# A change to a kernel

A Trainium2 kernel in raw Bass. Each change is traced through the code before it is run; then its result is given, and at the end why.

## The inputs

From the reference program:

~~~python
kernel_name = 'mk_flamingo_gated_d1_seqx_r4_0e9701'
~~~

The reference program's inputs, by name, type and shape:

~~~text
x: float32 [8, 256, 256]
ctx_1024: float32 [8, 256, 256]
mask_BxSxS2_ik1: int32 [8, 256, 256]
g_xattn: float32 [1]
g_ffn: float32 [1]
L0_xattn_Wq: float32 [256, 256]
L0_xattn_bq: float32 [256]
L0_xattn_Wk: float32 [256, 256]
L0_xattn_bk: float32 [256]
L0_xattn_Wv: float32 [256, 256]
L0_xattn_bv: float32 [256]
L0_xattn_ln_gamma: float32 [256]
L0_xattn_ln_beta: float32 [256]
L0_ffn_wqkv: float32 [2, 256, 1536]
L0_ffn_q_scale: float32 [2, 64]
L0_ffn_k_scale: float32 [2, 64]
L0_ffn_wo: float32 [2, 512, 256]
L0_ffn_ln_g: float32 [2, 256]
L0_ffn_ln_b: float32 [2, 256]
L0_ffn_w1: float32 [2, 256, 1364]
L0_ffn_b1: float32 [2, 1364]
L0_ffn_w2: float32 [2, 682, 256]
L0_ffn_b2: float32 [2, 256]
~~~

## The kernel

This version passes the check below. Parts that the changes do not touch are left out, as marked.

~~~python
from contextlib import ExitStack
import concourse.bass as bass
from concourse import mybir
P = 128
F32 = mybir.dt.float32
F32R = mybir.dt.float32r
I32 = mybir.dt.int32
ALU = mybir.AluOpType
ACT = mybir.ActivationFunctionType
AX = mybir.AxisListType
NEG = -1.0e30
LN_EPS = 1e-5
L2_EPS2 = 1e-24
HEADS, DH = 8, 64
QK_SCALE = 8.0
FMAX_DMA = 16
def wait(eng, semaphore, value):
    if isinstance(value, int) and value <= 0:
        return
    eng.wait_ge(semaphore, value)
def wait_apart(eng, passed, *waits):
    for semaphore, value in waits:
# ... lines 23 to 29 stand in the diff
    DEPTH = wqkv.shape[0]
    INNER = HEADS * DH
    PAIRS = HEADS // 2
    HID = w2.shape[1]
    HC = (HID + P - 1) // P
    HT = HID - (HC - 1) * P
    hrows = [P] * (HC - 1) + [HT]
    STEPS = DEPTH * NB
    XSCALE = float(D) ** -0.5
    YTC = S + 3
    NS = 3
# ... lines 41 to 44 left out
    with st:
        def sb(name, shape, dt=F32):
            return st.enter_context(nc.sbuf_tensor(name, shape, dt))
        def sem(name):
            return st.enter_context(nc.semaphore(name))
        wqkv_hl = [sb(f"wqkv_{n}", [P, KC, 3 * INNER], F32R) for n in ("hi", "lo")]
        wo_hl = [sb(f"wo_{n}", [P, PAIRS, D], F32R) for n in ("hi", "lo")]
# ... lines 52 to 57 stand in the diff
        tc_sb = [sb(f"tc_sb{l}", [P, T, 2, DH]) for l in range(DEPTH)]
        ts_sb = [sb(f"ts_sb{l}", [P, T, 2, DH]) for l in range(DEPTH)]
        bqk = sb("bqk", [P, 2, KC])
        bv_bc = sb("bv_bc", [P, D])
        gam_bc = sb("gam_bc", [P, D])
        bet_bc = sb("bet_bc", [P, D])
        b2_bc = [sb(f"b2_bc{l}", [P, D]) for l in range(DEPTH)]
        lgb = sb("lgb", [P, DEPTH, 2, KC])
        b1_sb = sb("b1_sb", [P, DEPTH, 2, HC])
# ... lines 67 to 81 left out
        wqkv_raw, wo_raw, w1_raw, w2_raw = (
# ... lines 83 to 94 left out
        sqb = sb("sqb", [P, 2 * INNER])
# ... lines 96 to 99 left out
        qz = sb("qz", [P, HEADS, S])
        kT = sb("kT", [P, PAIRS, S])
        vz = sb("vz", [P, T, PAIRS, 3, DH])
        sm = sb("sm", [P, NS, 3 * P])
        pr = sb("pr", [P, NS, 3 * P])
        pT = sb("pT", [P, 2, 3 * P])
# ... lines 106 to 120 stand in the diff
            return ps[:, i, :]
        def halves(i):
            return ps[:, i, :].rearrange("p (t n) -> p t n", t=2)
# ... lines 124 to 129 stand in the diff
            sem(n) for n in ("x_loaded", "c_loaded", "m_loaded", "xres_loaded"))
        xmid_stored, y_stored = sem("xmid_stored"), sem("y_stored")
        stats, var, eps_add, rstd_done = (
            [sem(f"{n}_{k}") for k in ("x", "ctx", "mid")] for n in ("stats", "var", "eps", "rstd"))
        (xn_done, c_tr, xn_tr, cT_done, xnT_done, k_mm, q_mm, v_mm, kT_x, qT_x,
         v_x, s_mm, mb_done, smax, nbx, exp_x, rlx, p_tr, pT_x, ctx_mm, xc_done, tn_done, tg_done,
         xmid_done, xrb_done, y_done_x) = (sem(n) for n in (
# ... lines 137 to 150 stand in the diff
             "gl_done", "u_done", "xb_done", "dn_mm", "yo_done", "res_done"))
        block = st.enter_context(nc.Block())
        def rows(ap):
            return ap.rearrange("(t p) d -> p t d", p=P)
        def flat(t):
# ... lines 156 to 195 left out
        def _(sp):
# ... lines 197 to 202 left out
            sp.dma_start(ident[:], ident_in).then_inc(ident_loaded, 16)
# ... lines 204 to 207 left out
            load_m(0)
            small = [(bqk[:, 0, :], bq.rearrange("(m p) -> p m", p=P)),
                     (bqk[:, 1, :], bk.rearrange("(m p) -> p m", p=P)),
                     (bv_bc[:], bv.partition_broadcast(P)),
                     (gam_bc[:], ln_gamma.partition_broadcast(P)),
# ... lines 213 to 219 stand in the diff
                          (qks[:, l, DH:2 * DH], k_scale[l, :].partition_broadcast(P)),
                          (lgb[:, l, 0, :], ln_g[l, :].rearrange("(k p) -> p k", p=P)),
                          (lgb[:, l, 1, :], ln_b[l, :].rearrange("(k p) -> p k", p=P))]
                for half in range(2):
                    o = half * HID
                    small += [(b1_sb[:, l, half, 0:HC - 1],
                               b1[l, o:o + HID - HT].rearrange("(c p) -> p c", p=P)),
                              (b1_sb[0:HT, l, half, HC - 1:HC],
# ... lines 228 to 231 left out
            def load_layer(l, first):
                wqkv_to, wo_to, w1_to, w2_to = raws(l)
                if first:
                    sp.dma_start(wqkv_to, wqkv[l].rearrange("(k p) n -> p k n", p=P)).then_inc(wa_in, 16)
                    sp.dma_start(wo_to, wo[l].rearrange("(k p) n -> p k n", p=P)).then_inc(wa_in, 16)
                else:
                    sp.dma_start(w1_to, w1[l].rearrange("(k p) n -> p k n", p=P)).then_inc(wb_in, 16)
# ... lines 239 to 267 left out
            def step(s, la, lf):
# ... lines 269 to 275 left out
                if la is not None:
                    wait(sp, x1_done, s)
                    sp.dma_start(flat(y_res), ystream[s]).then_inc(yres_in, 16)
                    if not (isinstance(s, int) and s == STEPS - 1):
                        wait(sp, y_tr, s + 1)
                        if la == 0:
                            wait(sp, res_stored, 16 * f)
                        else:
                            sp.wait_ge(res_stored, 16 * (s + 2 - NB))
                        sp.dma_start(flat(y_next), ystream[s + 1]).then_inc(ynext_in, 16)
                if lf == 1:
                    sp.wait_ge(res_done, f)
                    sp.dma_start(arena[:, XTILES + 2, :], xmid[f - NB]).then_inc(xm_in, 16)
                if lf is not None:
# ... lines 290 to 303 stand in the diff
        def _(pe):
            mm = nc.tensor.matmul
            def transpose_rows(src, b):
                for k in range(KC):
                    for t in range(T):
                        last = nc.tensor.transpose(bank(b)[:, k * S + t * P:k * S + t * P + P],
                                                   src[:, t, k * P:(k + 1) * P], ident[:])
                return last
            def split_product(out, lhsT, rhs, start, stop):
                for i, (a, b) in enumerate(((0, 0), (0, 1), (1, 0))):
                    last = mm(out, lhsT(a), rhs(b), start=(start and i == 0), stop=(stop and i == 2))
                return last
            pe.wait_ge(ident_loaded, 16)
            def project_T(w, src, b, done):
                for m in range(KC):
                    for k in range(KC):
                        last = mm(bank(b)[:, m * S:(m + 1) * S], w[:, k, m * P:(m + 1) * P],
                                  src[:, k, :], start=(k == 0), stop=(k == KC - 1))
                last.then_inc(done, 1)
            def turn(b, project, finish, ahead):
                if project:
# ... lines 325 to 336 left out
                    for t in range(T):
                        for k in range(KC):
                            last = mm(bank(4)[:, t * D:(t + 1) * D], cT[:, k, t * P:(t + 1) * P],
                                      wv_sb[:, k, :], start=(k == 0), stop=(k == KC - 1))
                    last.then_inc(v_mm, 1)
                if finish:
                    pe.wait_ge(exp_x, T * b)
                    wait(pe, pT_x, b - 1)
                    for kt in range(T):
                        for qt in range(T):
                            last = nc.tensor.transpose(bank(6)[:, kt * S + qt * P:kt * S + qt * P + P],
# ... lines 348 to 353 left out
                if finish:
# ... lines 355 to 357 left out
                    for qt in range(T):
                        for kt in range(T):
                            last = mm(bank(7)[:, qt * D:(qt + 1) * D], xpT[:, kt, qt * P:(qt + 1) * P],
                                      xv[:, kt, :], start=(kt == 0), stop=(kt == T - 1))
                    last.then_inc(ctx_mm, 1)
                if project:
                    pe.wait_ge(kT_x, KC * (b + 1))
                    pe.wait_ge(qT_x, KC * (b + 1))
                    wait(pe, smax, T * b)
                    for qt in range(T):
                        for k in range(KC):
                            last = mm(bank(5)[:, qt * S:(qt + 1) * S], xqT[:, k, qt * P:(qt + 1) * P],
                                      xkT[:, k, :], start=(k == 0), stop=(k == KC - 1))
                    last.then_inc(s_mm, 1)
            run_x(pe, turn)
# ... lines 373 to 387 stand in the diff
                            else:
                                pe.wait_ge(v_done, T * s + t)
                        if t == 0 and isinstance(s, int) and s in (0, NB):
                            pe.wait_ge(w_ready, PIECES * la + j + 1)
                        o = bank(i + j) if j < 2 else bank(2)
                        for k in range(KC):
                            c0 = k * YTC - k + t * P
                            last = split_product(o, lambda a: yT[a][:, c0:c0 + P],
                                                 lambda a: wqkv_hl[a][:, k, j * INNER:(j + 1) * INNER],
                                                 k == 0, k == KC - 1)
                        if j:
                            last.then_inc((None, qk_mm, v_mm2)[j], 1)
# ... lines 400 to 407 stand in the diff
                    else:
                        pe.wait_ge(u_raw, HC * f + c - 1)
                    for half in range(2):
                        o = half * HID + c * P
                        for k in range(KC):
                            last = split_product(ps[0:r, i, half * S:(half + 1) * S],
                                                 lambda a: w1_hl[a][:, k, o:o + r], lambda a: hT[a][:, k, :],
                                                 k == 0, k == KC - 1)
                    last.then_inc(up_mm, 1)
                def tr_heads(t):
                    i = 0 if t == 0 else 3
                    pe.wait_ge(sq_done, T * s + t + 1)
                    for j in range(2):
                        pe.wait_ge((sum_done, ks_done)[j], T * s + t + 1)
                        for c in range(PAIRS):
                            last = nc.tensor.transpose(bank(i + j)[:, c * P:(c + 1) * P],
# ... lines 424 to 426 left out
                def scores(h):
                    b = bank(h % NS)
                    if h >= NS:
                        pe.wait_ge(mx_done, T * (HEADS * s + h - NS + 1))
                    mm(b[:, 0:P], qz[:, h, 0:P], kT[:, h // 2, 0:P], start=True, stop=True)
                    mm(b[:, P:3 * P], qz[:, h, P:S], kT[:, h // 2, :], start=True, stop=True)\
                        .then_inc(s_mm2, 1)
# ... lines 434 to 441 left out
                def weighted(h):
# ... lines 443 to 445 left out
                    if j == 0:
                        if pair < 2:
                            if lf is not None:
                                pe.wait_ge(u_done, HC * s)
# ... lines 450 to 452 left out
                    mm(b[:, 0:S], v[0], pT[:, h % 2, P:3 * P], start=(j == 0), stop=False)
                    mm(b[:, P:S], v[1], pT[:, h % 2, 0:P], start=False, stop=(j == 1)).then_inc(pv_mm, 1)
                def down(n):
                    t, c = n // HC, n % HC
                    if n == 0:
                        pe.wait_ge(u_done, HC * s)
                    last = split_product(bank(7)[:, t * D:(t + 1) * D], lambda a: u[a][:, c, t * P:(t + 1) * P],
# ... lines 460 to 473 stand in the diff
                    tr_heads(0)
                if F:
                    up(2)
                    up(3)
                if A:
                    tr_heads(1)
                if F:
                    for c in range(4, HC):
                        up(c)
                if A:
                    pe.wait_ge(q_done, 2 * T * (s + 1))
                    pe.wait_ge(k_done, T * (s + 1))
                    pe.wait_ge(v_done, T * (s + 1))
                    for h in range(NS):
                        scores(h)
# ... lines 489 to 502 stand in the diff
                        pe.wait_ge(ynext_in, 16 * (s + 2))
                        pe.wait_ge(mx_done, T * HEADS * (s + 1))
                        transpose_rows(y_next, 0).then_inc(y_tr, 1)
                if F:
                    while n < T * HC:
                        down(n)
                        n += 1
                if A:
                    pe.wait_ge(o_done, PAIRS * (s + 1))
                    if isinstance(s, int) and s in (0, NB):
                        pe.wait_ge(w_ready, PIECES * la + FIRST)
                    for t in range(T):
                        for c in range(PAIRS):
                            last = split_product(bank(2)[:, t * D:(t + 1) * D],
# ... lines 517 to 522 stand in the diff
            A = nc.scalar.activation
            act.wait_ge(cst_in, 16 * 7)
            A(tg[:], g_in[:], ACT.Tanh).then_inc(tanh_done, 1)
            def high_parts(l, first):
# ... lines 527 to 532 stand in the diff
                def projected(i):
                    mm_done, done, dst, j = ((k_mm, kT_x, xkT, 1), (q_mm, qT_x, xqT, 0))[i]
                    act.wait_ge(mm_done, b + 1)
                    wait(act, s_mm, b)
                    for m in range(KC):
                        A(dst[:, m, :], halves(2 + i)[:, m, :], ACT.Identity,
                          bias=bqk[:, j, m:m + 1]).then_inc(done, 1)
                if project:
                    act.wait_ge(c_tr, b + 1)
                    wait(act, v_mm, b)
                    A(cT, halves(0), ACT.Copy).then_inc(cT_done, 1)
                    act.wait_ge(xn_tr, b + 1)
                    wait(act, q_mm, b)
                    A(xnT, halves(1), ACT.Copy).then_inc(xnT_done, 1)
# ... lines 547 to 565 left out
            def step(s, la, lf):
                f = s - 1
                def squares(t):
                    act.wait_ge(qk_mm, T * s + t + 1)
                    wait(act, ss_done, T * s + t)
                    i = 0 if t == 0 else 3
                    A(sqb[:].rearrange("p (a n) -> p a n", a=2), ps[:, i:i + 2, :], ACT.Square)\
                        .then_inc(sq_done, 1)
                def values(t):
                    act.wait_ge(v_mm2, T * s + t + 1)
                    wait(act, pv_mm, HEADS * s)
                    A(vz[:, t, :, 0:3:2, :], bank(2).rearrange("p (a j d) -> p a j d", a=PAIRS, j=2),
                      ACT.Copy).then_inc(v_done, 1)
                def gelu(c):
# ... lines 580 to 582 left out
                    A(gl[0:r, c % 2, :], ps[0:r, 5 + c % 2, S:2 * S], ACT.Gelu,
                      bias=b1_sb[0:r, lf, 1, c:c + 1]).then_inc(gl_done, 1)
                def heads_T(t):
# ... lines 586 to 595 left out
                    A(kT[:, :, t * P:(t + 1) * P], bank(i + 1).rearrange("p (c n) -> p c n", c=PAIRS),
                      ACT.Copy).then_inc(k_done, 1)
                def exps(h):
                    act.wait_ge(nb_done, HEADS * s + h + 1)
                    if h >= NS:
                        act.wait_ge(pt_tr, HEADS * s + h - NS + 1)
                    wait(act, rl_done, HEADS * s)
                    for t, (a, b) in enumerate(((0, P), (P, 3 * P))):
                        A(pr[:, h % NS, a:b], sm[:, h % NS, a:b], ACT.Exp, bias=nb[:, h, t:t + 1],
                          scale=rn8[:, t, h:h + 1], accum_out=ls[:, h, t:t + 1]).then_inc(e_done, 1)
                def probs_T(h):
                    act.wait_ge(pt_tr, HEADS * s + h + 1)
                    wait(act, pv_mm, HEADS * s + h - 1)
                    A(pT[:, h % 2, :], bank(3 + h % 2)[:, 0:3 * P], ACT.Copy).then_inc(pT_done, 1)
                def heads_out(pair):
                    act.wait_ge(pv_mm, HEADS * s + 2 * pair + 2)
                    wait(act, wo_mm, s)
                    A(oT[0][:, pair, :], bank(5 + pair % 2)[:, 0:S], ACT.Copy).then_inc(o_high, 1)
# ... lines 614 to 628 stand in the diff
                    heads_T(0)
                if lf is not None:
                    gelu(2)
                    gelu(3)
                if la is not None:
                    heads_T(1)
                if lf is not None:
# ... lines 636 to 653 left out
        def _(dve):
            V = nc.vector
            for part in yT:
                V.memset(part[:].bitcast(F32), 0.0).then_inc(zeros_set, 1)
            V.memset(qz[:], 0.0).then_inc(zeros_set, 1)
# ... lines 659 to 665 stand in the diff
            def statistics(kind, n, values):
                for t in range(T):
                    V.bn_stats(xst[:, kind, t, :], values[:, t, :]).then_inc(stats[kind], 1)
                for t in range(T):
                    wait_apart(dve, dve_passed, (stats[kind], T * n + t + 1))
                    V.bn_aggr(xmv[:, kind, t, :], xst[:, kind, t, :]).then_inc(var[kind], 1)
            def normalised(kind, n, dst, src, done):
                dve.wait_ge(rstd_done[kind], n + 1)
                for t in range(T):
                    V.tensor_scalar(dst[:, t, :], src[:, t, :], xmv[:, kind, t, 0:1], xrs[:, kind, t:t + 1],
                                    ALU.subtract, ALU.mult).then_inc(done, 1)
            def turn(b, project, finish, ahead):
                if project:
                    dve.wait_ge(m_loaded, 16 * (b + 1))
                    wait(dve, smax, T * b)
                    V.tensor_scalar(mbias, m_in, 0, NEG, ALU.is_equal, ALU.mult).then_inc(mb_done, 1)
# ... lines 682 to 711 left out
                if project:
                    wait_apart(dve, dve_passed, (s_mm, b + 1),
                                               (mb_done, b + 1),
                                               (exp_x, T * b))
                    for t in range(T):
                        V.tensor_tensor_reduce(xs[:, t, :], halves(5)[:, t, :], mbias[:, t, :], 1.0, NEG,
                                               ALU.add, ALU.max, xmx[:, t:t + 1]).then_inc(smax, 1)
                    dve.wait_ge(smax, T * (b + 1))
                    V.tensor_scalar(xnb[:], xmx[:], -XSCALE, None, ALU.mult).then_inc(nbx, 1)
# ... lines 721 to 723 left out
                if project:
                    dve.wait_ge(exp_x, T * (b + 1))
                    wait(dve, xc_done, T * b)
                    V.reciprocal(xrl[:], xl[:]).then_inc(rlx, 1)
            def low_parts(l, first):
# ... lines 729 to 734 stand in the diff
                V.tensor_tensor(lo, halves(0), hi.bitcast(F32), ALU.subtract).then_inc(yT_done, 1)
            dve.wait_ge(x_loaded, 16)
            statistics(0, 0, x_in)
            normalised(0, 0, xn, x_in, xn_done)
            dve.wait_ge(cst_in, 16 * 7)
            dve.wait_ge(tanh_done, 1)
            V.tensor_scalar(gam_bc[:], gam_bc[:], tg[:, 0:1], None, ALU.mult).then_inc(prep_done, 1)
            V.tensor_scalar(bet_bc[:], bet_bc[:], tg[:, 0:1], None, ALU.mult).then_inc(prep_done, 1)
            dve.wait_ge(prep_done, 2)
            run_x(dve, turn, lambda: low_parts(0, True))
            dve.wait_ge(cst2_in, CONSTS)
            H = DH // 2
            for l in range(DEPTH):
                sc = qks[:, l, :].rearrange("p (a d) -> p a d", a=2).unsqueeze(1).to_broadcast([P, T, 2, DH])
                cos, sin = (rtab[:, :, i, :].rearrange("p t (a d) -> p t a d", a=2) for i in range(2))
                V.tensor_tensor(tc_sb[l][:], cos, sc, ALU.mult).then_inc(prep_done, 1)
                V.tensor_tensor(ts_sb[l][:, :, :, 0:H], sin[:, :, :, 0:H], sc[:, :, :, H:DH],
                                ALU.mult).then_inc(prep_done, 1)
# ... lines 753 to 757 left out
            def step(s, la, lf):
                f = s - 1
                def norms(t):
                    dve.wait_ge(sq_done, T * s + t + 1)
                    wait(dve, rn_done, T * (s - 1) + t + 1 if not isinstance(s, int) or s else 0)
                    V.tensor_reduce(ss[:, t, :], sqb[:].rearrange("p (h d) -> p h d", d=DH), AX.X,
                                    ALU.add).then_inc(ss_done, 1)
                def rotate(t):
                    i = 0 if t == 0 else 3
                    wait(dve, qk_tr, 2 * (T * (s - 1) + t + 1) if not isinstance(s, int) or s else 0)
                    wait(dve, sum_done, T * s + t)
                    qk = ps[:, i:i + 2, :].rearrange("p a (h d) -> p a h d", d=DH)
                    a1, a2 = (b.rearrange("p (a h d) -> p a h d", a=2, d=DH) for b in (t1[:, t, :], t2))
                    tc = tc_sb[la][:, t].unsqueeze(2).to_broadcast([P, 2, HEADS, DH])
                    ts = ts_sb[la][:, t].unsqueeze(2).to_broadcast([P, 2, HEADS, DH])
                    V.tensor_tensor(a1, qk, tc, ALU.mult)
                    V.tensor_tensor(a2[:, :, :, 0:H], qk[:, :, :, H:DH], ts[:, :, :, 0:H], ALU.mult)
                    V.tensor_tensor(a2[:, :, :, H:DH], qk[:, :, :, 0:H], ts[:, :, :, H:DH], ALU.mult)\
                        .then_inc(rot_done, 1)
                def add_rotated(t):
                    dve.wait_ge(rot_done, T * s + t + 1)
                    V.tensor_tensor(t1[:, t, :], t1[:, t, :], t2, ALU.add).then_inc(sum_done, 1)
                def scale_keys(t):
                    dve.wait_ge(sum_done, T * s + t + 1)
                    dve.wait_ge(rn_done, T * s + t + 1)
                    kh = t1[:, t, INNER:2 * INNER].rearrange("p (h d) -> p h d", d=DH)
# ... lines 784 to 797 stand in the diff
                    wait(dve, u_done, HC * f + c - 1)
                    r = hrows[c]
                    full = u_full[0:r, c % 2, :]
                    V.scalar_tensor_tensor(full, ps[0:r, 5 + c % 2, 0:S], b1_sb[0:r, lf, 0, c:c + 1],
                                           gl[0:r, c % 2, :], ALU.add, ALU.mult).then_inc(u_raw, 1)
                    dve.wait_ge(u_raw, HC * f + c + 1)
                    V.tensor_copy(u[0][0:r, c, :], full).then_inc(u_high, 1)
                def low_oT(pair):
                    dve.wait_ge(o_high, PAIRS * s + pair + 1)
                    V.tensor_tensor(oT[1][:, pair, :], bank(5 + pair % 2)[:, 0:S],
                                    oT[0][:, pair, :].bitcast(F32), ALU.subtract).then_inc(o_done, 1)
                def row_max(h):
                    wait_apart(dve, dve_passed, (s_mm2, HEADS * s + h + 1),
                               (e_done, T * (HEADS * s + max(0, h - NS + 1))),
                               (nb_done, HEADS * s))
                    for t, (a, b) in enumerate(((0, P), (P, 3 * P))):
                        V.tensor_tensor_reduce(sm[:, h % NS, a:b], bank(h % NS)[:, a:b], wmask[:, a:b], 1.0,
                                               NEG, ALU.add, ALU.max, mx[:, h, t:t + 1]).then_inc(mx_done, 1)
                    dve.wait_ge(mx_done, T * (HEADS * s + h + 1))
                    dve.wait_ge(rn8_done, 2 * T * (s + 1))
                    V.tensor_tensor(nb[:, h, :], mx[:, h, :], nrn8[:, :, h], ALU.mult).then_inc(nb_done, 1)
                def row_sum(h):
                    dve.wait_ge(e_done, T * (HEADS * s + h + 1))
# ... lines 821 to 856 stand in the diff
                    scale_keys(1)
                if F:
                    for c in range(2, HC):
                        gated(c)
# ... lines 861 to 868 stand in the diff
                            low_oT((h - 4) // 2)
                    low_oT(PAIRS - 2)
                    low_oT(PAIRS - 1)
                    if not (isinstance(s, int) and s == STEPS - 1):
                        low_yT(s + 2)
                if F:
                    dve.wait_ge(dn_mm, s)
                    dve.wait_ge(xb_done, s)
                    wait(dve, res_stored, 16 * f)
                    V.tensor_tensor(yo, halves(7), x1b, ALU.add).then_inc(yo_done if lf else res_done, 1)
                    if lf == 1:
                        dve.wait_ge(yo_done, s - NB)
                        dve.wait_ge(xm_in, 16 * (s - NB))
                        V.scalar_tensor_tensor(yo, yo, tg[:, 1:2], xm_res,
                                               ALU.mult, ALU.add).then_inc(res_done, 1)
# ... lines 884 to 893 stand in the diff
        def _(pool):
            G = nc.gpsimd
            pool.wait_ge(zeros_set, ZEROS)
            def rstd(var, dst, a, b, after_a):
                G.tensor_scalar(dst, var, LN_EPS, 1.0, ALU.add, ALU.mult).then_inc(a, 1)
# ... lines 899 to 917 left out
            def step(s, la, lf):
# ... lines 919 to 936 left out
                def normalise(h):
                    wait_apart(pool, pool_passed, (rl_done, HEADS * s + h + 1))
                    for t, (a, b) in enumerate(((0, P), (P, 3 * P))):
                        G.tensor_scalar(pr[:, h % NS, a:b], pr[:, h % NS, a:b], rl[:, h, t:t + 1], 1.0,
                                        ALU.mult, ALU.mult).then_inc(pn_done, 1)
                if lf is not None:
                    wait_apart(pool, pool_passed, (hbn, T * s),
# ... lines 944 to 947 left out
                if lf is not None:
                    pool.wait_ge(x1_done, s)
                    wait(pool, res_done, f)
                    G.tensor_tensor(x1b, x1[:], b2_bc[lf][:].unsqueeze(1).to_broadcast([P, T, D]),
                                    ALU.add).then_inc(xb_done, 1)
                if la is not None:
                    inverse_norms(1)
                if lf is not None:
                    for c in range(HC):
                        low_u(c)
                if la is not None:
# ... lines 959 to 966 stand in the diff
    inv = (np.float32(1.0) / np.float32(10000.0) ** (half / np.float32(DH))).astype(np.float32)
    t = np.arange(S, dtype=np.float32)
    fr = t[:, None] * inv[None, :]
    base = (half + np.float32(0.4 * DH)) / np.float32(1.4 * DH)
    power = (t - S // 2) / np.float32(64)
    sc = base[None, :].astype(np.float64) ** power[:, None].astype(np.float64)
    cos, sin = np.cos(fr.astype(np.float64)), np.sin(fr.astype(np.float64))
    def both(a, b):
        return np.concatenate([a, b], axis=1)
    tab = np.stack([both(both(cos * sc, cos * sc), both(cos / sc, cos / sc)),
                    both(both(-sin * sc, sin * sc), both(-sin / sc, sin / sc))], axis=1)
    tab = tab.reshape(S // P, P, 2, 2 * DH).transpose(1, 0, 2, 3)
# ... lines 979 to 985 stand in the diff
        'L0_ffn_b1', 'L0_ffn_w2', 'L0_ffn_b2']
def kernel(**inputs):
    import numpy as np
# ... lines 989 to 996 stand in the diff
    out = nc.dram_tensor("out", arrays['x'].shape, F32, kind="ExternalOutput").ap()
    build(nc, *args, out)
    r = run_bass_kernel_spmd(nc, [arrays], core_ids=[0])
    return r.results[0]["out"]
~~~

## The check

Each version is built for the chip and then run in the instruction-level simulator with its race detector on. The run must end, and the outputs must be finite and agree with the reference within bounds. A version can fail by a data race, a semaphore race, a deadlock, NaN or inf, wrong values, a read of memory that it has not written, or a refusal by the build. The simulator fills memory that was never written with NaN and refuses most reads of bytes that still belong to an earlier tile.

## Change 1, to the kernel above

~~~diff
--- before.py
+++ after.py
@@ -23,7 +23,7 @@
         wait(eng, semaphore, value)
     eng.sem_inc(passed, 1)
 def build(nc, x, ctx_in, mask, g_xattn, g_ffn, Wq, bq, Wk, bk, Wv, bv, ln_gamma, ln_beta,
-          wqkv, q_scale, k_scale, wo, ln_g, ln_b, w1, b1, w2, b2, rot_tab, win_mask, ident_in, out):
+          wqkv, q_scale, k_scale, wo, ln_g, ln_b, w1, b1, w2, b2, rot_tab, win_mask, ident_in, shift_in, out):
     NB, S, D = x.shape
     T = S // P
     KC = D // P
@@ -52,6 +52,7 @@
         w1_hl = [sb(f"w1_{n}", [P, KC, 2 * HID], F32R) for n in ("hi", "lo")]
         w2_hl = [sb(f"w2_{n}", [P, HC, D], F32R) for n in ("hi", "lo")]
         ident = sb("ident", [P, P])
+        shift = sb("shift", [P, 2 * P])
         wmask = sb("wmask", [P, 3 * P])
         rtab = sb("rtab", [P, T, 2, 2 * DH])
         qks = sb("qks", [P, DEPTH, 2 * DH])
@@ -106,15 +107,13 @@
         mx, nb, ls, rl = (sb(n, [P, HEADS, T]) for n in ("mx", "nb", "ls", "rl"))
         oT = [sb(f"oT_{n}", [P, PAIRS, S], F32R) for n in ("hi", "lo")]
         x1 = sb("x1", [P, T, D])
-        hb = sb("hb", [P, T, D])
-        hst = sb("hst", [P, T, 6])
+        hst = sb("hst", [P, T, 2, 6])
         hmv = sb("hmv", [P, T, 2])
         hrs = sb("hrs", [P, T])
         hn = sb("hn", [P, T, D])
-        hT_full = hn[:].rearrange("p t d -> p (t d)").rearrange("p (k n) -> p k n", k=KC)
         hT = [sb(f"hT_{n}", [P, KC, S], F32R) for n in ("hi", "lo")]
         gl = sb("gl", [P, 2, S])
-        u_full = sqb[:, 0:2 * S].rearrange("p (i n) -> p i n", i=2)
+        u_full = sb("u_full", [P, 2, S])
         u = [sb(f"u_{n}", [P, HC, S], F32R) for n in ("hi", "lo")]
         ps = st.enter_context(nc.psum_tensor("ps", [P, 8, 512], F32))
         def bank(i):
@@ -124,6 +123,7 @@
         ident_loaded, wx_in, cst_in, cst2_in, wa_in, wb_in = (
             sem(n) for n in ("ident_loaded", "wx_in", "cst_in", "cst2_in", "wa_in", "wb_in"))
         w_high, w_ready = sem("w_high"), sem("w_ready")
+        b1_mm, b1_done, w1_scaled = sem("b1_mm"), sem("b1_done"), sem("w1_scaled")
         zeros_set, tanh_done, prep_done = sem("zeros_set"), sem("tanh_done"), sem("prep_done")
         dve_passed, pool_passed = sem("dve_passed"), sem("pool_passed")
         x_loaded, c_loaded, m_loaded, xres_loaded = (
@@ -137,14 +137,14 @@
              "xn_done", "c_tr", "xn_tr", "cT_done", "xnT_done", "k_mm", "q_mm",
              "v_mm", "kT_x", "qT_x", "v_x", "s_mm", "mb_done", "smax", "nbx", "exp_x", "rlx", "p_tr",
              "pT_x", "ctx_mm", "xc_done", "tn_done", "tg_done", "xmid_done", "xrb_done", "y_done_x"))
-        ynext_in, yres_in, xm_in, h_in, res_stored = (
-            sem(n) for n in ("ynext_in", "yres_in", "xm_in", "h_in", "res_stored"))
-        (y_tr, yT_high, yT_done, qk_mm, v_mm2, sq_done, ss_done, ssc_done, rn_done, rn8_done, rot_done, sum_done,
-         ks_done, v_done, o_high, hT_high, hT_aff, u_raw, u_high, qk_tr, q_done, k_done, s_mm2, mx_done, nb_done, e_done, rl_done,
+        ynext_in, yres_in, xm_in, res_stored = (
+            sem(n) for n in ("ynext_in", "yres_in", "xm_in", "res_stored"))
+        (y_tr, sh_mm, yT_high, yT_done, qk_mm, v_mm2, sq_done, ss_done, ssc_done, rn_done, rn8_done, rot_done, sum_done,
+         ks_done, v_done, o_high, hT_high, u_raw, u_high, qk_tr, q_done, k_done, s_mm2, mx_done, nb_done, e_done, rl_done,
          pn_done, pt_tr, pT_done, pv_mm, o_done, wo_mm, x1_done, hbn_a, hbn, heps, hrstd, hn_done, h_tr,
          hT_done, up_mm, gl_done, u_done, xb_done, dn_mm, yo_done, res_done) = (sem(n) for n in (
-             "y_tr", "yT_high", "yT_done", "qk_mm", "v_mm2", "sq_done", "ss_done", "ssc_done", "rn_done",
-             "rn8_done", "rot_done", "sum_done", "ks_done", "v_done", "o_high", "hT_high", "hT_aff", "u_raw",
+             "y_tr", "sh_mm", "yT_high", "yT_done", "qk_mm", "v_mm2", "sq_done", "ss_done", "ssc_done", "rn_done",
+             "rn8_done", "rot_done", "sum_done", "ks_done", "v_done", "o_high", "hT_high", "u_raw",
              "u_high", "qk_tr", "q_done", "k_done", "s_mm2",
              "mx_done", "nb_done", "e_done", "rl_done", "pn_done", "pt_tr", "pT_done", "pv_mm", "o_done",
              "wo_mm", "x1_done", "hbn_a", "hbn", "heps", "hrstd", "hn_done", "h_tr", "hT_done", "up_mm",
@@ -213,7 +213,7 @@
                      (bet_bc[:], ln_beta.partition_broadcast(P)),
                      (g_in[:, 0:1], g_xattn.partition_broadcast(P)),
                      (g_in[:, 1:2], g_ffn.partition_broadcast(P)),
-                     (wmask[:], win_mask), (rtab[:], rot_tab)]
+                     (shift[:], shift_in), (wmask[:], win_mask), (rtab[:], rot_tab)]
             for l in range(DEPTH):
                 small += [(b2_bc[l][:], b2[l, :].partition_broadcast(P)),
                           (qks[:, l, 0:DH], q_scale[l, :].partition_broadcast(P)),
@@ -290,14 +290,6 @@
                     sp.wait_ge(res_done, s)
                     sp.dma_start(rows(out[f - NB]) if lf else ystream[f + NB].rearrange("p (t d) -> p t d", t=T),
                                  yo).then_inc(res_stored, 16)
-                if la is not None:
-                    sp.wait_ge(x1_done, s + 1)
-                    wait(sp, hn_done, s)
-                    sp.dma_start(hb[:, :, 0:P], x1[:, :, 0:P]).then_inc(h_in, 16)
-                    a = P - 16
-                    sp.dma_start(hb[1:a + 1, :, P:D], x1[0:a, :, P:D]).then_inc(h_in, 16)
-                    sp.dma_start(hb[a + 1:P, :, P:D], x1[a:P - 1, :, P:D]).then_inc(h_in, 16)
-                    sp.dma_start(hb[0:1, 1, P:D], x1[P - 1:P, 0, P:D]).then_inc(h_in, 16)
             run_steps(sp, step)
             sp.wait_ge(res_stored, 16 * STEPS)
         @block.tensor
@@ -373,15 +365,26 @@
             pe.wait_ge(zeros_set, ZEROS)
             pe.wait_ge(ynext_in, 16)
             transpose_rows(y_next, 0).then_inc(y_tr, 1)
+            def bias_products(l):
+                pe.wait_ge(wb_in, 48 * (l + 1))
+                wait(pe, res_done, NB * l)
+                for c in range(HC):
+                    for half in range(2):
+                        o = half * HID + c * P
+                        for k in range(KC):
+                            last = mm(ps[0:hrows[c], 7, half * HC + c:half * HC + c + 1],
+                                      w1_raw[:, k, o:o + hrows[c]], lgb[:, l, 1, k:k + 1],
+                                      start=(k == 0), stop=(k == KC - 1))
+                last.then_inc(b1_mm, 1)
             def step(s, la, lf):
                 f = s - 1
-                def project(t):
+                def project(t, parts):
                     i = 0 if t == 0 else 3
-                    if t == 0:
+                    if t == 0 and 0 in parts:
                         pe.wait_ge(yT_done, s + 1)
-                    else:
+                    elif 0 in parts:
                         wait(pe, pT_done, HEADS * s)
-                    for j in range(3):
+                    for j in parts:
                         if j == 2:
                             if t == 0:
                                 wait(pe, x1_done, s)
@@ -400,8 +403,8 @@
                 def up(c):
                     i, r = 5 + c % 2, hrows[c]
                     if c == 0:
-                        pe.wait_ge(hT_done, KC * s)
-                        if isinstance(s, int) and s in (1, NB + 1):
+                        pe.wait_ge(hT_done, s)
+                        if lf == 1 or (isinstance(s, int) and s == 1):
                             pe.wait_ge(w_ready, PIECES * (lf + 1))
                     if c < 2:
                         pe.wait_ge(o_done, PAIRS * s)
@@ -460,14 +463,29 @@
                                          lambda a: w2_hl[a][:, c, :], c == 0, c == HC - 1)
                     if n == T * HC - 1:
                         last.then_inc(dn_mm, 1)
+                def shift_rows():
+                    pe.wait_ge(x1_done, s)
+                    wait(pe, res_done, f)
+                    if lf == 1 or (isinstance(s, int) and s == 1):
+                        pe.wait_ge(b1_done, 2 * (lf + 1))
+                    o = bank(7)[:, 0:T * P].rearrange("p (t n) -> p t n", t=T)
+                    mm(o[:, 0, :], shift[:, 0:P], x1[:, 0, P:D], start=True, stop=True)
+                    mm(o[:, 1, :], shift[:, 0:P], x1[:, 1, P:D], start=True, stop=False)
+                    mm(o[:, 1, :], shift[:, P:2 * P], x1[:, 0, P:D], start=False, stop=True).then_inc(sh_mm, 1)
                 A, F = la is not None, lf is not None
                 if A:
-                    project(0)
-                    project(1)
+                    project(0, (0, 1))
+                if F:
+                    shift_rows()
+                if A:
+                    project(0, (2,))
+                    project(1, (0, 1))
                 if F:
                     pe.wait_ge(hn_done, s)
-                    wait(pe, res_done, f)
                     transpose_rows(hn, 7).then_inc(h_tr, 1)
+                if A:
+                    project(1, (2,))
+                if F:
                     up(0)
                     up(1)
                 if A:
@@ -489,14 +507,14 @@
                 n = 0
                 if A:
                     for h in range(HEADS + 1):
+                        if h + NS < HEADS:
+                            scores(h + NS)
                         if h < HEADS:
                             tr_probs(h)
                         if F:
                             while n * (HEADS + 2) < T * HC * (h + 1):
                                 down(n)
                                 n += 1
-                        if h + NS < HEADS:
-                            scores(h + NS)
                         if h:
                             weighted(h - 1)
                     if not (isinstance(s, int) and s == STEPS - 1):
@@ -517,6 +535,8 @@
                                                  lambda a: oT[a][:, c, t * P:(t + 1) * P],
                                                  lambda a: wo_hl[a][:, c, :], c == 0, c == PAIRS - 1)
                     last.then_inc(wo_mm, 1)
+                if isinstance(s, int) and s in (0, NB):
+                    bias_products(la)
             run_steps(pe, step)
         @block.scalar
         def _(act):
@@ -527,6 +547,8 @@
                 act.wait_ge(wa_in if first else wb_in, 16 * (2 if first else 3) * (l + 1))
                 if l:
                     act.wait_ge(wo_mm if first else dn_mm, NB)
+                if not first:
+                    act.wait_ge(w1_scaled, KC * (l + 1))
                 for full, high, low in pieces(l, first):
                     A(high, full, ACT.Copy).then_inc(w_high, 1)
             def turn(b, project, finish, ahead):
@@ -614,15 +636,16 @@
                 if isinstance(s, int) and s == NB:
                     high_parts(1, True)
                 if la is not None:
-                    for t in range(T):
-                        squares(t)
-                        values(t)
+                    squares(0)
+                    values(0)
                 if lf is not None:
                     act.wait_ge(h_tr, s)
                     wait(act, up_mm, HC * f)
-                    for k in range(KC):
-                        A(hT[0][:, k, :], halves(7)[:, k, :], ACT.Identity, scale=lgb[:, lf, 0, k:k + 1],
-                          bias=lgb[:, lf, 1, k:k + 1]).then_inc(hT_high, 1)
+                    A(hT[0][:], halves(7), ACT.Copy).then_inc(hT_high, 1)
+                if la is not None:
+                    squares(1)
+                    values(1)
+                if lf is not None:
                     gelu(0)
                     gelu(1)
                 if la is not None:
@@ -659,7 +682,6 @@
             V.memset(vz[:], 0.0).then_inc(zeros_set, 1)
             for part in u:
                 V.memset(part[:].bitcast(F32), 0.0).then_inc(zeros_set, 1)
-            V.memset(hb[:], 0.0).then_inc(zeros_set, 1)
             V.memset(nhalf[:], -0.5).then_inc(zeros_set, 1)
             for part in w2_hl:
                 V.memset(part[:, HC - 1, :].bitcast(F32), 0.0).then_inc(zeros_set, 1)
@@ -729,6 +751,17 @@
                 for i, (full, high, low) in enumerate(pieces(l, first)):
                     dve.wait_ge(w_high, PIECES * l + (0 if first else FIRST) + i + 1)
                     V.tensor_tensor(low, full, high.bitcast(F32), ALU.subtract).then_inc(w_ready, 1)
+            def fold_affine(l):
+                dve.wait_ge(b1_mm, l + 1)
+                sums = ps[:, 7, 0:2 * HC].rearrange("p (h c) -> p h c", h=2)
+                for r, c in ((P, slice(0, HC - 1)), (HT, slice(HC - 1, HC))):
+                    V.tensor_tensor(b1_sb[0:r, l, :, c], b1_sb[0:r, l, :, c], sums[0:r, :, c],
+                                    ALU.add).then_inc(b1_done, 1)
+                for k in range(KC):
+                    V.tensor_scalar(w1_raw[:, k, :], w1_raw[:, k, :], lgb[:, l, 0, k:k + 1], None,
+                                    ALU.mult).then_inc(w1_scaled, 1)
+                dve.wait_ge(b1_done, 2 * (l + 1))
+                dve.wait_ge(w1_scaled, KC * (l + 1))
             def low_yT(n):
                 dve.wait_ge(yT_high, n)
                 hi, lo = (p[:].rearrange("p (k c) -> p k c", c=YTC)[:, :, 0:S] for p in yT)
@@ -784,14 +817,8 @@
                     rk = rn[:, t, HEADS:2 * HEADS].unsqueeze(2).to_broadcast([P, HEADS, DH])
                     V.tensor_tensor(kh, kh, rk, ALU.mult).then_inc(ks_done, 1)
                 def low_hT():
-                    dve.wait_ge(hT_high, KC * s)
-                    for k in range(KC):
-                        V.tensor_scalar(hT_full[:, k, :], halves(7)[:, k, :], lgb[:, lf, 0, k:k + 1],
-                                        lgb[:, lf, 1, k:k + 1], ALU.mult, ALU.add).then_inc(hT_aff, 1)
-                    for k in range(KC):
-                        dve.wait_ge(hT_aff, KC * f + k + 1)
-                        V.tensor_tensor(hT[1][:, k, :], hT_full[:, k, :], hT[0][:, k, :].bitcast(F32),
-                                        ALU.subtract).then_inc(hT_done, 1)
+                    dve.wait_ge(hT_high, s)
+                    V.tensor_tensor(hT[1][:], halves(7), hT[0][:].bitcast(F32), ALU.subtract).then_inc(hT_done, 1)
                 def gated(c):
                     dve.wait_ge(gl_done, HC * f + c + 1)
                     wait(dve, dn_mm, f)
@@ -821,36 +848,46 @@
                     wait(dve, pn_done, T * HEADS * s)
                     V.reciprocal(rl[:, h, :], ls[:, h, :]).then_inc(rl_done, 1)
                 A, F = la is not None, lf is not None
-                if F:
-                    dve.wait_ge(h_in, 64 * s)
+                def shifted_halves(t):
+                    return (x1[:, t, 0:P], bank(7)[:, t * P:(t + 1) * P])
+                def row_statistics():
+                    dve.wait_ge(sh_mm, s)
                     for t in range(T):
-                        V.bn_stats(hst[:, t, :], hb[:, t, :]).then_inc(hbn_a, 1)
+                        for i, half in enumerate(shifted_halves(t)):
+                            V.bn_stats(hst[:, t, i, :], half).then_inc(hbn_a, 1)
                     wait(dve, heps, f)
                     for t in range(T):
-                        wait_apart(dve, dve_passed, (hbn_a, T * f + t + 1))
-                        V.bn_aggr(hmv[:, t, :], hst[:, t, :]).then_inc(hbn, 1)
-                if isinstance(s, int) and s == NB:
-                    low_parts(1, True)
-                if A:
-                    norms(0)
-                    rotate(0)
-                if F:
+                        wait_apart(dve, dve_passed, (hbn_a, 2 * (T * f + t + 1)))
+                        V.bn_aggr(hmv[:, t, :], hst[:, t, :, :]).then_inc(hbn, 1)
+                def normalise_rows():
                     dve.wait_ge(hrstd, s)
                     wait(dve, h_tr, f)
                     for t in range(T):
-                        last = V.tensor_scalar(hn[:, t, :], hb[:, t, :], hmv[:, t, 0:1], hrs[:, t:t + 1],
-                                               ALU.subtract, ALU.mult)
+                        for i, half in enumerate(shifted_halves(t)):
+                            last = V.tensor_scalar(hn[:, t, i * P:(i + 1) * P], half, hmv[:, t, 0:1],
+                                                   hrs[:, t:t + 1], ALU.subtract, ALU.mult)
                     last.then_inc(hn_done, 1)
+                if isinstance(s, int) and s == NB:
+                    low_parts(1, True)
+                if F:
+                    row_statistics()
+                if A:
+                    norms(0)
+                if F:
+                    normalise_rows()
+                if A:
+                    rotate(0)
+                if F:
+                    low_hT()
                 if A:
                     add_rotated(0)
                     norms(1)
                     scale_keys(0)
                 if F:
-                    low_hT()
+                    gated(0)
                 if A:
                     rotate(1)
                 if F:
-                    gated(0)
                     gated(1)
                 if A:
                     add_rotated(1)
@@ -861,8 +898,10 @@
                 if A:
                     for h in range(NS):
                         row_max(h)
+                    row_sum(0)
                     for h in range(HEADS):
-                        row_sum(h)
+                        if h + 1 < HEADS:
+                            row_sum(h + 1)
                         if h + NS < HEADS:
                             row_max(h + NS)
                         if h >= 4 and h % 2 == 0:
@@ -884,10 +923,11 @@
                 if A:
                     dve.wait_ge(wo_mm, s + 1)
                     dve.wait_ge(yres_in, 16 * (s + 1))
-                    wait(dve, h_in, 64 * s)
+                    wait(dve, hn_done, s)
                     wait(dve, xb_done, s)
                     V.tensor_tensor(x1[:], halves(2), y_res[:], ALU.add).then_inc(x1_done, 1)
                 if isinstance(s, int) and s in (0, NB):
+                    fold_affine(la)
                     low_parts(la, False)
             run_steps(dve, step)
         @block.gpsimd
@@ -959,8 +999,8 @@
                     for h in range(HEADS):
                         normalise(h)
             run_steps(pool, step)
-CONSTS = 16 * 20
-ZEROS = 8 + 2
+CONSTS = 16 * 21
+ZEROS = 7 + 2
 def host_tables(S):
     import numpy as np
     half = np.arange(0, DH, 2, dtype=np.float32)
@@ -979,7 +1019,8 @@
     i, j = np.arange(P)[:, None], np.arange(P)[None, :]
     own, prev = np.where(j <= i, 0.0, NEG), np.where(j >= i, 0.0, NEG)
     return (np.ascontiguousarray(tab, np.float32),
-            np.concatenate([own, prev, own], axis=1).astype(np.float32), np.eye(P, dtype=np.float32))
+            np.concatenate([own, prev, own], axis=1).astype(np.float32), np.eye(P, dtype=np.float32),
+            np.eye(P, 2 * P, 1, dtype=np.float32))
 _INS = ['x', 'ctx_1024', 'mask_BxSxS2_ik1', 'g_xattn', 'g_ffn', 'L0_xattn_Wq', 'L0_xattn_bq', 'L0_xattn_Wk',
         'L0_xattn_bk', 'L0_xattn_Wv', 'L0_xattn_bv', 'L0_xattn_ln_gamma', 'L0_xattn_ln_beta', 'L0_ffn_wqkv',
         'L0_ffn_q_scale', 'L0_ffn_k_scale', 'L0_ffn_wo', 'L0_ffn_ln_g', 'L0_ffn_ln_b', 'L0_ffn_w1',
@@ -989,8 +1030,8 @@
     import concourse.bacc as bacc
     from concourse.bass_utils import run_bass_kernel_spmd
     arrays = {n: np.ascontiguousarray(inputs[n]) for n in _INS}
-    tab, win, eye = host_tables(arrays['x'].shape[1])
-    arrays.update(rot_tab=tab, win_mask=win, identity=eye)
+    tab, win, eye, down = host_tables(arrays['x'].shape[1])
+    arrays.update(rot_tab=tab, win_mask=win, identity=eye, row_shift=down)
     nc = bacc.Bacc("TRN2", target_bir_lowering=False, num_devices=1)
     args = [nc.dram_tensor(n, a.shape, mybir.dt.from_np(a.dtype), kind="ExternalInput").ap()
             for n, a in arrays.items()]
~~~

### Trace

Step 1, hunks in order.
- Signature: adds `shift_in`. SBUF: adds `shift` [P,256]; `hb` and `hT_full` go; `hst` becomes [P,T,2,6]; `u_full` gets its own buffer instead of a view of `sqb`.
- Semaphores: adds `b1_mm`, `b1_done`, `w1_scaled`, `sh_mm`; drops `h_in`, `hT_aff`.
- SP: one more constant DMA; the four `hb` DMAs go, with waits on `x1_done` and `hn_done`.
- PE: `bias_products` (bank 7), `project(t, parts)`, `up` waits `hT_done` s, `shift_rows` (bank 7), transposes moved, `scores(h + NS)` before `tr_probs(h)`.
- ACT: `w1_scaled` wait; squares/values split around one copy into `hT[0]`.
- DVE: one memset less, `fold_affine`, one-instruction `low_hT`, statistics from `x1` and bank 7, new order, `row_sum` one head ahead, x1 guard on `hn_done`.
- Host: `CONSTS` 21, `ZEROS` 9, `np.eye(P, 2 * P, 1)`.

Step 2, shift arithmetic. T=2 and KC=2. `shift[i,i+1]=1`. A matmul gives `lhsT.T @ rhs`, so `shift[:, 0:P]` puts x1 row m-1 in row m and zero in row 0. The second half has its only one at [127,128], so x1[127, t=0] goes to row 0 of t=1. That equals the removed `hb` DMAs, with the memset zero at t=0 row 0. For t=1, `start=True, stop=False` then `start=False, stop=True`; the t=1 start clears the bank's bits after the t=0 group is complete, so nothing is lost.

Step 3, constants. `small` begins with seven entries (bqk twice, bv, gam, bet, g_in twice), matching `cst_in, 16 * 7`; `shift` is eighth, behind `cst2_in`. Before: 2 + 2·(5+4)=20; now 21. Memsets: 2 yT + qz + vz + 2 u + nhalf + 2 w2_hl = 9. The dictionary order rot_tab, win_mask, identity, row_shift matches the signature.

Step 4, does PE read `shift` or `lgb` before their DMA lands? PE has no printed `cst2_in` wait. In step 0, `tr_heads` waits `sum_done`, which DVE raises after `dve.wait_ge(cst2_in, CONSTS)`. `bias_products(0)` and the first `shift_rows` (s=1) follow it on PE. Ordered.

Step 5, bank 7 in time. In step s, `shift_rows` waits `res_done` f, so the previous DVE read of down results is finished. DVE reads after `sh_mm` s. `transpose_rows(hn, 7)` waits `hn_done` s, raised on the last of four in-order DVE reads. ACT copies after `h_tr` s; DVE subtracts after `hT_high` s, so the two do not collide. `down(0)` waits `u_done` HC*s, which needs `gated`, later than `low_hT` on DVE. No overlap remains.

Step 6, bias products. At s=0 the bank's last x-phase readers are earlier than the DVE work behind `sum_done`. At s=NB, `res_done` NB covers step NB's own down result. DVE raises it before x1 in the same step, so it does not circle back. The following `shift_rows` waits `b1_done` 2 at s=1 and 4 for lf=1; `fold_affine` gives two per layer. Each column is its own group, closed before the next start. HT rows are read only as `sums[0:HT]`; every row read was written.

Step 7, folding. (g·n+b)W = n(gW)+bW. The bias uses unscaled `w1_raw`: DVE scales only after `b1_mm`. ACT splits after `w1_scaled` KC*(l+1); low parts follow on DVE after their own-engine waits. gelu reads `b1_sb` behind `up_mm`, and `up(0)` waits `w_ready`, later on DVE than the bias add. Whether `raws(1)` and `pieces(1, ...)` name the same `w1_raw` is in left-out lines; so is ACT's call of `high_parts(la, False)`. With l=1 that call waits `dn_mm` NB, so it can only stand late in step NB. No fault is shown.

Step 8, x1 reuse. The removed `h_in` guard protected x1 from the DMAs. Now PE reads x1. DVE's rewrite at the end of step s follows its own `dve.wait_ge(sh_mm, s)`; Pool's read is covered by `xb_done` s. `x1_done` is s at the first use in step s. `hn` is overwritten only after `h_tr` f.

Step 9, statistics. `hbn_a` rises by 4 per step; the waits are 4f+2 and 4f+4, matching two stats per t. `bn_aggr` takes [P,2,6], two equal chunks of 128. `hrstd` comes from Pool after `hbn`, so `hmv` is settled. Each DVE instruction has at most one PSUM tensor input, and PSUM reads are legal there.

Step 10, is there a cycle in the new head of a step? PE: project(0) q,k; shift; project(0) v; project(1) q,k; transpose after `hn_done`. DVE: statistics need `sh_mm`; `norms(0)` needs `squares(0)`, fed by the first projection; normalise needs Pool, whose possible prerequisites `hbn` and `ss_done` are already supplied. ACT: `values(0)` needs project(0) v, then `h_tr`. Then project(1) v needs `values(0)`; `squares(1)` needs `ss_done`. DVE `low_hT`, `norms(1)`, `scale_keys(0)` come before `gated(0)`. PE up(0), up(1), `tr_heads(0)` need only those; up(2) needs `gated(0)`, up(3) `gated(1)`. No cycle. `squares(1)` and `rotate(1)` share banks 3,4, but `norms(1)` waits `sq_done` first.

Step 11, does the moved score or the early row sum block? `scores(h+3)` waits `mx_done` for head h only. At h=0, `row_sum(1)` needs exps(1), whose row_max is done. At h=4, `row_sum(5)` needs exps(5), which needs `tr_probs(2)`. At h=6, `row_sum(7)` needs exps(7), hence `tr_probs(4)`; `weighted(4)` needs `low_oT(0)`, done at h=4. The last loop pass issues no row sum. The order closes, with ACT's exact interleaving unseen.

Step 12, buffers. `u_full` no longer aliases `sqb`, so moving `squares(1)` cannot disturb it; its reuse keeps `u_done` HC*f+c-1. `hT` is rewritten after `up_mm` HC*f. Net SBUF growth is about 1.1 KiB per partition; the full total cannot be formed.

Step 13, weighing. No printed line gives a race, cycle, unwritten read or wrong term. The riskiest new access is `shift_rows` and `bias_products` sharing bank 7, closed by `pe.wait_ge(b1_done, 2 * (lf + 1))` and `wait(pe, res_done, f)`. Residual doubt lies in the hidden `raws`/`pieces`. The forecast is a pass.

Verdict before the run: it passes the check (chance of passing: 83 in 100).

### Result

The version passed the check.

## Why change 1 passed

A near version failed with a data race:

~~~text
PsumBankConflict: PSUM bank conflict (core 0): DVE READ(ps) and the earlier PE WRITE(ps) both use PSUM bank 7, partitions 0-31, and nothing orders them: the earlier instruction is PE instruction #2467 and engine DVE is only synchronized with PE instructions through #2452.
Prior Instruction I-1753 :  PE Matmult out=[dt.float32@ps_set+3712:[[4096, 128], [1, 128]]] in=[dt.float32@x1_set+128:[[512, 128], [1, 128]], dt.float32@shift_set+128:[[256, 128], [1, 128]]] start_tensor_calc=False stop_tensor_calc=True tile_size=(128, 128) tile_position=(0, 0)  update:S[sh_mm]++1
[cut]
~~~

From that version to this one:

~~~diff
--- before.py
+++ after.py
@@ -405,5 +405,5 @@
                     if c == 0:
                         pe.wait_ge(hT_done, s)
-                        if isinstance(s, int) and s in (1, NB + 1):
+                        if lf == 1 or (isinstance(s, int) and s == 1):
                             pe.wait_ge(w_ready, PIECES * (lf + 1))
                     if c < 2:
@@ -467,5 +467,5 @@
                     pe.wait_ge(x1_done, s)
                     wait(pe, res_done, f)
-                    if isinstance(s, int) and s in (1, NB + 1):
+                    if lf == 1 or (isinstance(s, int) and s == 1):
                         pe.wait_ge(b1_done, 2 * (lf + 1))
                     o = bank(7)[:, 0:T * P].rearrange("p (t n) -> p t n", t=T)
~~~

Bank 7 is the weak place. `bias_products` puts the bias sums there, and DVE reads them in `fold_affine`. The next step's `shift_rows` then overwrites the same columns.

At the layer switch, DVE in step NB raises `x1_done` to NB+1 before it calls `fold_affine(la)`. PE's `pe.wait_ge(x1_done, s)` and `wait(pe, res_done, f)` can therefore both pass while the sums are still unread. Only `pe.wait_ge(b1_done, 2 * (lf + 1))` holds PE back, since both bias additions raise `b1_done`.

The near version asked for that wait only under `isinstance(s, int) and s in (1, NB + 1)`. Its message names a PE matmul that updates `sh_mm` and writes at 3712, which is 7·512+128, the second shifted block. A DVE read of bank 7 is not ordered after it. The message does not print that read, but the repair names it: at `shift_rows` it adds only a wait for `b1_done`, which only the two bias additions of `fold_affine` raise, and `s == 1` was already covered, so the read is layer 1's. The numbers fit, if only the matmuls are counted: #2467 is 15 after #2452, and from the last bias product to the reported matmul stand 12 matmuls of `project(0, (0, 1))` and 3 of `shift_rows`.

It follows that step NB+1 reaches `step` with a symbolic `s`, though `run_steps` is not printed. `lf == 1` places the wait on every layer 1 step, where b1_done ≥ 4 stays true once it is met. The same change restores the `w_ready` wait in `up`.

The deciding rule is the Trainium skill's PSUM page: two engines' accesses to one bank and quadrant must be ordered. The message agrees.

The trace in hindsight. The forecast was right. Steps 6 and 13 decided it: both name the `b1_done` wait, and step 6 gives its values, 2 at s=1 and 4 for lf=1. Step 6 did not show that `x1_done` is raised ahead of `fold_affine`, which makes the wait necessary. Resting on left-out lines or a guess: step 6 on bank 7's x-phase readers, step 7 on `raws` and `pieces`, step 10 on Pool's prerequisites, step 11 on what `weighted(4)` waits for and on ACT's interleaving. The pass settles those doubts for this build in the simulator; the chip was not run.

To carry over. When a scratch PSUM bank is lent to a one-off job at a layer switch, check that the wait guarding its next writer is really emitted when the step index is a loop variable, and that it counts the reader itself rather than an earlier result of the same engine.
